# A change to a kernel

A Trainium2 kernel in raw Bass. Each change is traced through the code before it is run; then its result is given, and at the end why.

## The inputs

From the reference program:

~~~python
kernel_name = 'mk_flamingo_gated_d2_seqx_r8_8b44d5'
~~~

The reference program's inputs, by name, type and shape:

~~~text
x: float32 [8, 128, 256]
ctx_2048: float32 [8, 128, 256]
g_xattn: float32 [2]
g_ffn: float32 [2]
L0_xattn_ssm_kernel: float32 [16, 256]
L0_xattn_D: float32 [16]
L0_ffn_gate_w: float32 [32, 256]
L0_ffn_w_gate_up: float32 [32, 256, 352]
L0_ffn_w_down: float32 [32, 176, 256]
L0_ffn_ws_gate_up: float32 [256, 704]
L0_ffn_ws_down: float32 [352, 256]
L1_xattn_encoding: float32 [2, 1, 1, 256, 8]
L1_xattn_Wq: float32 [128, 128]
L1_xattn_bq: float32 [128]
L1_xattn_Wk: float32 [128, 128]
L1_xattn_bk: float32 [128]
L1_xattn_Wv: float32 [128, 128]
L1_xattn_bv: float32 [128]
L1_xattn_Wm: float32 [128, 128]
L1_xattn_bm: float32 [128]
L1_ffn_router_w: float32 [256, 8]
L1_ffn_Wa: float32 [8, 256, 128]
L1_ffn_Wb: float32 [8, 128, 256]
~~~

## The kernel

This version passes the check below. Parts that the changes do not touch are left out, as marked.

~~~python
from contextlib import ExitStack
import concourse.bass as bass
from concourse import mybir
F32 = mybir.dt.float32
BF16 = mybir.dt.bfloat16
I32 = mybir.dt.int32
ALU = mybir.AluOpType
ACT = mybir.ActivationFunctionType
AX = mybir.AxisListType.X
B, S, L = 8, 128, 256
P = 128
LB = L // P
T = B * S
NH, HD = 16, 8
# ... lines 15 to 19 left out
SLOTC = 64
KT0 = E0 * SLOTC // P
SH = 2 * INTER
SHF = [(0, 128), (128, 128), (256, 96)]
# ... lines 24 to 32 stand in the diff
    with es:
        def sb(name, shape, dt=F32):
            return es.enter_context(nc.sbuf_tensor(name, shape, dt))
        def sem(name):
            return es.enter_context(nc.semaphore(name))
# ... lines 38 to 44 stand in the diff
        XNT = CTX[:, :, :].rearrange("p b l -> p (b l)").rearrange("p (k t) -> p k t", k=LB)
        R1 = sb("R1", [P, 8192])
        R2 = sb("R2", [P, 16384])
        V9 = sb("V9", [P, LB, B, NH, HD + 1])
# ... lines 49 to 52 left out
        WG = sb("WG", [P, NRING, LB, 2 * INTER])
        WD = sb("WD", [HI, NRING, 2, L])
        IDF = sb("IDF", [P, P])
# ... lines 56 to 58 left out
        WST = R1[:, 0:512].rearrange("p (w n) -> p w n", w=4)
        WT = sb("WT", [P, 4, P])
        PWT = sb("PWT", [P, 2, P])
        BST = R1[0:6, 512:640]
        BT = sb("BT", [P, 6])
        BVB = sb("BVB", [P, P])
        GW = sb("GW", [E0, L])
        GT = sb("GT", [P, LB, E0])
        RW = sb("RW", [P, LB, E1])
        GR = sb("GR", [P, 4])
        TGT = sb("TGT", [P, 4])
        STT = sb("STT", [P, B, 6])
        MV = sb("MV", [P, B, 2])
        RS = sb("RS", [P, B])
# ... lines 73 to 78 stand in the diff
        ENC = sb("ENC", [P, LB, 2, HD])
        IOT = sb("IOT", [P, CAP], F32)
        RM = sb("RM", [P, B, E0])
        LTG = sb("LTG", [P, NG, NG])
        PS = es.enter_context(nc.psum_tensor("PS", [P, 8, 512], F32))
        def r2(a, n, pat=None, **kw):
            v = R2[:, a:a + n]
            return v.rearrange(pat, **kw) if pat else v
# ... lines 87 to 93 left out
        def rope_views(base):
            return dict(a=base[:, 0:512], b=base[:, 512:1024],
                        parts=base[:, 1024:1792].bitcast(BF16).rearrange("p (s n) -> p s n", s=3))
        KR = rope_views(SA[:, :, :].rearrange("p s n -> p (s n)")[:, 0:1024 + 768])
        EB = SA[:, 2, 0:512].rearrange("p (k f c) -> p k f c", k=LB, f=2)
# ... lines 99 to 114 left out
        SC = small(256).rearrange("p (b e) -> p b e", b=B)
# ... lines 116 to 129 left out
        WS = sb("WS", [P, KT0])
        TH = sb("TH", [P, 2, 256])
        A1 = sb("A1", [P, 512])
        AT = sb("AT", [HI, 2, 2, 2, SLOTC])
# ... lines 134 to 162 stand in the diff
        EQ4 = small4(64).rearrange("p (b e) -> p b e", b=B)
        PF4 = small4(64).rearrange("p (b e) -> p b e", b=B)
        EX4 = small4(64).rearrange("p (b e) -> p b e", b=B)
        C4 = small4(8)
# ... lines 167 to 171 left out
        ld_ctx, ld_x, ld_ssm, ld_w, ld_enc, ld_g, ld_sh = (sem(n) for n in (
            "ld_ctx", "ld_x", "ld_ssm", "ld_w", "ld_enc", "ld_g", "ld_sh"))
        ld_exp = [sem(f"ld_exp{i}") for i in range(NRING)]
        kpad_out, ld_tt, const_ok, kpad_ok = (sem(n) for n in ("kpad_out", "ld_tt", "const_ok", "kpad_ok"))
# ... lines 176 to 179 left out
        kp_pe, kp_free, kp_parts, kp_out = sem("kp_pe"), sem("kp_free"), sem("kp_parts"), sem("kp_out")
        cast_in, cast_out = sem("cast_in"), sem("cast_out")
        enc_ok, f_ok = sem("enc_ok"), sem("f_ok")
        ln_var, ln_pow, ln_ok = sem("ln_var"), sem("ln_pow"), sem("ln_ok")
        ot_pe, ot_x = sem("ot_pe"), sem("ot_x")
        rows_out, zrow_out = sem("rows_out"), sem("zrow_out")
        xt_pe, xt_act = sem("xt_pe"), sem("xt_act")
        lg_pe, ss_ok, ex_ok, selb_ok, pos_pe = (sem(n) for n in ("lg_pe", "ss_ok", "ex_ok", "selb_ok", "pos_pe"))
        sh_pe, sh_th, sh_act = sem("sh_pe"), sem("sh_th"), sem("sh_act")
        oh_ok, oht_pe, oht_ok, ix_pe, ix_ok = (sem(n) for n in ("oh_ok", "oht_pe", "oht_ok", "ix_pe", "ix_ok"))
        xg_in = [sem(f"xg_in{i}") for i in range(4)]
        xb_pe, xb_act, gu_pe, th_ok, at_ok, y_pe, y_ok = (sem(n) for n in (
            "xb_pe", "xb_act", "gu_pe", "th_ok", "at_ok", "y_pe", "y_ok"))
# ... lines 193 to 208 stand in the diff
        def _(sp):
            sp.dma_start(CTX[:, :, :], ctx_in.rearrange("b s l -> s b l")).then_inc(ld_ctx, 16)
            sp.dma_start(KPAD[:, P:P + L], ssm).then_inc(ld_ssm, 16)
            sp.dma_start(DSK[:, :], dskip.rearrange("(h a) -> h a", a=1)).then_inc(ld_ssm, 16)
            sp.dma_start(X[:, :, :], x.rearrange("b s l -> s b l")).then_inc(ld_x, 16)
            sp.wait_ge(kpad_ok, 1)
            sp.dma_start(kpad_d.ap(), KPAD).then_inc(kpad_out, 16)
            sp.wait_ge(kpad_out, 16)
            tap = bass.AP(tensor=kpad_d, offset=1, ap=[[1, P], [P + L, NH], [1, L]])
            sp.dma_start(TT, tap).then_inc(ld_tt, 16)
# ... lines 219 to 221 left out
            for c in range(QC):
                sp.wait_ge(kp_parts, c + 1)
                sp.dma_start(kparts_d.ap().rearrange("s p n -> p s n")[:, :, c * 512:c * 512 + 512],
                             KR["parts"]).then_inc(kp_out, 16)
            sp.wait_ge(ln_ok, 2)
            sp.dma_start(rows_d.ap()[1:T + 1, :].rearrange("(b s) l -> s b l", b=B), XN[:, :, :])\
              .then_inc(rows_out, 16)
            for e in range(NRING, E0):
                sp.wait_ge(y_pe, (e - NRING) // 2 + 1)
                sp.dma_start(WG[:, e % NRING, :, :], wgu[e].rearrange("(k p) f -> p k f", p=P))\
# ... lines 232 to 271 stand in the diff
                  .then_inc(out_dma, 16)
            sp.wait_ge(out_dma, 32)
            sp.wait_ge(zrow_out, 16)
        @block.gpsimd
        def _(pool):
            n = [0]
            def done(ins):
                n[0] += 1
                ins.then_inc(pool_step, 1)
                pool.wait_ge(pool_step, n[0])
            done(pool.memset(IDF[:, :], 0.0))
# ... lines 283 to 317 stand in the diff
                    pool.wait_ge(conv_done, h - 3)
                head = KT[:, :, h * HD:h * HD + HD]
                pool.tensor_tensor(KV[:, h % 4, :].rearrange("p (k j i) -> p k j i", j=HD, i=HD),
                                   head.unsqueeze(3).to_broadcast([P, LB * B, HD, HD]),
# ... lines 322 to 339 left out
                if h == 7:
                    pool.iota(RH[:, :, :, 0], [[P, B], [0, KT0]], base=0, channel_multiplier=0,
                              allow_small_or_imprecise_dtypes=True).then_inc(const_ok, 1)
                    pool.iota(RH[:, :, :, 1], [[0, B], [0, KT0]], base=1, channel_multiplier=1,
                              allow_small_or_imprecise_dtypes=True).then_inc(const_ok, 1)
                    done(pool.memset(SELE[:, :, :], 0.0))
                    for s in range(3):
                        done(pool.affine_select(out=SELE[:, :, :], in_=SELE[:, :, :], compare_op=ALU.not_equal,
                                                fill=1.0, base=-s * E1, pattern=[[-1, E1], [0, P]],
                                                channel_multiplier=1))
                    pool.memset(V9[:, :, :, :, HD:HD + 1], 1.0).then_inc(const_ok, 1)
                if h == 9:
# ... lines 352 to 358 stand in the diff
            for k in range(KT0):
                if k >= 4:
                    pool.wait_ge(xb_pe, k - 3)
# ... lines 362 to 375 stand in the diff
            def job(dst, src):
                act.wait_ge(job_pe, jn[0] + 1)
                act.activation(dst, src, ACT.Copy).then_inc(job_act, 1)
# ... lines 379 to 381 left out
            def casts(parts, a, k, sem_in):
                for s in range(2):
                    act.wait_ge(cast_in, 2 * k + s + 1)
                    act.activation(parts[:, s, :], a, ACT.Copy).then_inc(cast_out, 1)
# ... lines 386 to 402 left out
            def turn_in(base):
                for g in range(4):
                    act.wait_ge(xt_pe, base + g + 1)
                    act.activation(XNT[:, g // 2, (g % 2) * 512:(g % 2) * 512 + 512], bank(6 + g % 2), ACT.Copy)\
                        .then_inc(xt_act, 1)
# ... lines 408 to 419 left out
            for k in range(KT0):
# ... lines 421 to 423 left out
                act.activation(XB[:, k % 2, :, :], PS[:, 1, 0:256], ACT.Copy).then_inc(xb_act, 1)
                act.wait_ge(oht_pe, k + 1)
                act.activation(OHT[:, k, :], PS[:, 6 + k % 2, :].bitcast(BF16), ACT.Copy).then_inc(oht_ok, 1)
# ... lines 427 to 429 left out
                act.activation(TH[0:HI, k % 2, :], PS[0:HI, 2 + k % 2, 0:256], ACT.Tanh, scale=0.5)\
                    .then_inc(th_ok, 1)
# ... lines 432 to 447 stand in the diff
            act.activation(CPT[:, :], PS[0:24, 3, :].bitcast(BF16), ACT.Copy).then_inc(ct_ok, 1)
            for u in range(2 * E1):
                act.wait_ge(cb_pe, u + 1)
                if u >= 2:
                    act.wait_ge(ae_ok, u - 1)
# ... lines 453 to 460 stand in the diff
                if jn[0] >= 2:
# ... lines 462 to 471 left out
            for g in range(4):
                lb, b0 = divmod(4 * g, B)
                job([turn(CR[:, b0 + i, lb, :], i * P) for i in range(4)])
            pe.wait_ge(ln_ok, 1)
            for g in range(4):
                lb, b0 = divmod(4 * g, B)
# ... lines 478 to 484 left out
            def conv(h):
# ... lines 486 to 490 left out
                b0 = 2 + 2 * (h % 2)
                pe.matmul(PS[:, b0, :], TT[:, h, 0:P], KV[:, h % 4, 0:512], start=True, stop=True)
# ... lines 493 to 505 stand in the diff
                for i in range(4):
                    fs.append(lambda bk_, i=i: pe.matmul(PS[:, bk_, i * P:i * P + P],
                                                         CTX[:, b0 + i, lb * P:lb * P + P], WT[:, 1, :],
                                                         start=True, stop=True))
                job(fs)
            for h in range(NH):
                conv(h)
# ... lines 513 to 519 stand in the diff
            for g in range(4):
# ... lines 521 to 525 left out
            def turn_in(base, wait_free):
                for g in range(4):
                    if g >= 2:
                        pe.wait_ge(xt_act, base + g - 1)
                    for i in range(4):
                        t = (g % 2) * 4 + i
                        last = pe.transpose(PS[:, 6 + g % 2, i * P:i * P + P],
                                            XN[:, t, (g // 2) * P:(g // 2) * P + P], IDF[:, :])
                    last.then_inc(xt_pe, 1)
# ... lines 535 to 630 left out
            for b in range(B):
# ... lines 632 to 634 left out
                for k in range(KT0):
                    if b == 0:
                        pe.wait_ge(y_ok, k + 1)
                    for s in range(3):
                        last = pe.matmul(o, OHT[:, k, b * P:b * P + P], Y[:, k, s, :], start=False,
# ... lines 640 to 665 stand in the diff
                    pe.wait_ge(p_ok, G - 1)
# ... lines 667 to 728 stand in the diff
                                     start=(k == 0), stop=(k == 1))
# ... lines 730 to 767 left out
        def _(dve):
            n = [0]
            def done(ins):
                n[0] += 1
                ins.then_inc(dve_step, 1)
# ... lines 773 to 803 stand in the diff
            for k in range(LB):
                ins = dve.tensor_copy(EB[:, k].rearrange("p f (d h) -> p f d h", h=NH),
                                      bc(ENC[:, k], [P, 2, HD, NH], 3))
            ins.then_inc(enc_ok, 1)
            def two(v):
                return v.rearrange("p (b n) -> p b n", b=2)
            def rope(c, R, bias, sem_pe, sem_free, sem_parts, out_wait, cast0, b0):
                dve.wait_ge(sem_pe, c + 1)
                if out_wait:
                    out_wait()
                dve.scalar_tensor_tensor(out=two(R["a"]), in0=two(PS[:, b0, :]), scalar=BT[:, bias:bias + 1],
                                         in1=bc(FQ[:, 0, :], [P, 2, L], 1), op0=ALU.add, op1=ALU.mult)
                dve.scalar_tensor_tensor(out=two(R["b"]), in0=two(PS[:, b0 + 1, :]), scalar=BT[:, bias + 1:bias + 2],
                                         in1=bc(FQ[:, 1, :], [P, 2, L], 1), op0=ALU.add, op1=ALU.mult)\
                    .then_inc(sem_free, 1)
                dve.wait_ge(sem_free, c + 1)
                dve.tensor_tensor(R["a"], R["a"], R["b"], ALU.add).then_inc(cast_in, 1)
                dve.wait_ge(cast_out, 2 * cast0 + 1)
                dve.tensor_tensor(R["a"], R["a"], R["parts"][:, 0, :], ALU.subtract).then_inc(cast_in, 1)
                dve.wait_ge(cast_out, 2 * cast0 + 2)
                dve.tensor_tensor(R["parts"][:, 2, :], R["a"], R["parts"][:, 1, :], ALU.subtract)\
                    .then_inc(sem_parts, 1)
# ... lines 826 to 828 left out
                def w():
                    if c >= 1:
                        dve.wait_ge(kp_out, 16 * c)
# ... lines 832 to 841 left out
            def zmul(h):
                dve.wait_ge(conv_done, h + 1)
                b0 = 2 + 2 * (h % 2)
# ... lines 845 to 858 left out
            for g in range(4):
                dve.wait_ge(ot_pe, g + 1)
                v = X[:, 2 * g:2 * g + 2, :].rearrange("p b l -> p (b l)")
                ins = dve.scalar_tensor_tensor(out=v, in0=PS[:, 2 + g, :], scalar=TGT[:, 0:1], in1=v,
# ... lines 863 to 869 stand in the diff
            done(dve.tensor_reduce(GS, LG.rearrange("p b (g k) -> p b g k", g=NG), AX, ALU.max))
            sh4 = [P, B, NG, NG]
            dve.tensor_tensor(C1, bc(GS, sh4, 2), bc(GS, sh4, 3), ALU.is_gt)
# ... lines 873 to 880 left out
            for b in range(B):
                ins = dve.max(M8[:, b, :], SC[:, b, :])
# ... lines 883 to 965 left out
            for k in range(KT0):
                silu(k)
# ... lines 968 to 986 stand in the diff
                                  AX, ALU.max).then_inc(s_max, 1)
            def maxparts(b):
                dve.wait_ge(s_max, NH * (b + 1))
                if b >= 1:
                    dve.wait_ge(ms_ok, b)
                if b >= 1:
                    dve.wait_ge(mt_pe, b)
                m = MX.rearrange("p h m -> p (h m)")
                done(dve.tensor_scalar(MS[:, 0, :], m, -1.0, None, ALU.mult))
                done(dve.scalar_tensor_tensor(out=MXR, in0=m, scalar=-1.0, in1=MS[:, 0, :], op0=ALU.mult,
# ... lines 997 to 1060 stand in the diff
                                   bc(RS[:, :], s8, 2), ALU.mult))
            for b in range(B):
                ins = dve.max(M84[:, b, :], LG4[:, b, :])
# ... lines 1064 to 1066 left out
            dve.tensor_tensor(LG4, LG4, bc(M84[:, :, 0], s8, 2), ALU.subtract).then_inc(ss4_ok, 1)
# ... lines 1068 to 1119 left out
~~~

## The check

Each version is built for the chip and then run in the instruction-level simulator with its race detector on. The run must end, and the outputs must be finite and agree with the reference within bounds. A version can fail by a data race, a semaphore race, a deadlock, NaN or inf, wrong values, a read of memory that it has not written, or a refusal by the build. The simulator fills memory that was never written with NaN and refuses most reads of bytes that still belong to an earlier tile. The race detector takes semaphore waits and drains, with what follows from them, as order. Queue order serves between TensorE's matmuls and transposes, except in the row-tile case below; on another engine it does not order a compute instruction's write after an earlier compute instruction's read, whatever the distance. It also counts as data races, when nothing orders them, two engines on one PSUM bank and 32-partition quadrant, reads included; two matmuls from different row tiles of one tiling mode into one bank and quadrant; and two Pool instructions in which different Q7 cores both read or both write the same 16 partitions, the cores being counted from each operand's start partition. A wait on an engine's compute instruction covers its earlier compute instructions. Most reads of SBUF or PSUM bytes last written under another tensor's name are refused, padding included.

## Change 1, to the kernel above

~~~diff
--- before.py
+++ after.py
@@ -24,9 +24,10 @@
 NRING = 6
 E1, RANK, TOPK1 = 8, 128, 2
 EPS = 1e-5
-TERMS = [(0, 0), (0, 1), (1, 0), (0, 2), (2, 0), (1, 1)]
-NT = len(TERMS) * HD
+NT = 9 * HD
 SROWS = NT + 3
+UN = NH // 2
+LEAD = 11
 def build(nc, x, ctx_in, g_xattn, g_ffn, ssm, dskip, gate_w, wgu, wdn, wsgu, wsdn, enc,
           wq, bq, wk, bk, wv, bv, wm, bm, rw, wa, wb, out):
     es = ExitStack()
@@ -38,7 +39,7 @@
         kpad_d = nc.dram_tensor("kpad_d", [NH, P + L], F32, kind="Internal")
         rows_d = nc.dram_tensor("rows_d", [T + 1, L], F32, kind="Internal")
         kparts_d = nc.dram_tensor("kparts_d", [3, P, T * 2], BF16, kind="Internal")
-        qparts_d = nc.dram_tensor("qparts_d", [3, P, T * 2], BF16, kind="Internal")
+        qparts_d = nc.dram_tensor("qparts_d", [5, P, T * 2], BF16, kind="Internal")
         X = sb("X", [P, B, L])
         XN = sb("XN", [P, B, L])
         CTX = sb("CTX", [P, B, L])
@@ -73,6 +74,8 @@
         RSA = sb("RSA", [P, B])
         RSB = sb("RSB", [P, B])
         MH = sb("MH", [P, B])
+        NQ = sb("NQ", [P, B])
+        BMG = sb("BMG", [P, 1])
         KPAD = R1[0:NH, 640:640 + P + L]
         DSK = sb("DSK", [NH, 1])
         ZROW = sb("ZROW", [1, L])
@@ -134,29 +137,34 @@
         YR = sb("YR", [P, L])
         THS = R2[:, 8192:8192 + 1024].rearrange("p (s n) -> p s n", s=2)
         A1S = R2[:, 9216:9216 + 512]
-        KST = R1[:, 0:4096].bitcast(BF16).rearrange("p (s h n) -> p s h n", s=2, h=NH)
-        QST = R1[:, 4096:8192].bitcast(BF16).rearrange("p (s h n) -> p s h n", s=2, h=NH)
+        def stacks(r1, r2_):
+            return [r1.bitcast(BF16)[:, i * 4096:i * 4096 + 4096].rearrange("p (h n) -> p h n", h=NH)
+                    for i in range(2)] + [r2_.bitcast(BF16).rearrange("p (h n) -> p h n", h=NH)]
+        KST = stacks(R1[:, 0:4096], r2(8192, 2048))
+        QST = stacks(R1[:, 4096:8192], r2(10240, 2048))
         QR = rope_views(R2[:, 0:1792])
-        PE_ = r2(2048, 2048, "p (s h m n) -> p s h m n", s=2, h=2, m=LB)
-        MX = r2(4096, 32, "p (h m) -> p h m", h=NH)
-        MXR = r2(4128, 32)
-        MS = r2(4160, 48).bitcast(BF16).rearrange("p (s n) -> p s n", s=3)
-        MR = r2(4224, 64).bitcast(BF16)
-        RO = r2(4288, 32, "p (m h) -> p m h", m=LB)
-        ON = r2(4352, 256, "p (m d h) -> p m d h", m=LB, d=HD)
-        OT = r2(4608, 256)
-        TMP = r2(4864, 256)
-        WA = r2(8192, 2048, "p (e k r) -> p e k r", e=E1, k=LB)
-        WB = r2(10240, 2048, "p (e n) -> p e n", e=E1)
+        PX = r2(2048, 4096, "p (s h m n) -> p s h m n", s=4, h=2, m=LB)
+        MX = r2(6144, 32, "p (h m) -> p h m", h=NH)
+        MXR = r2(6176, 32)
+        MS = r2(6208, 48).bitcast(BF16).rearrange("p (s n) -> p s n", s=3)
+        MR = r2(6272, 64).bitcast(BF16)
+        RO = r2(6336, 32, "p (m h) -> p m h", m=LB)
+        ON = r2(6400, 256, "p (m d h) -> p m d h", m=LB, d=HD)
+        OT = r2(6656, 256)
+        TMP = r2(6912, 256)
+        SQ = r2(7168, 256)
+        OTS = r2(12288, 2048, "p (s q n) -> p s q n", s=2, q=NH // 4)
+        V32 = r2(14336, 2048, "p (s m h c) -> p s m h c", s=2, m=LB, h=NH)
+        WGF = WG[:, :, :, :].rearrange("p s k f -> p (s k f)")
+        WA = WGF[:, 0:2048].rearrange("p (e k r) -> p e k r", e=E1, k=LB)
+        WB = WGF[:, 2048:4096].rearrange("p (e n) -> p e n", e=E1)
         CB = r2(12288, 1024, "p (s n) -> p s n", s=2)
         AE = r2(13312, 1024, "p (s n) -> p s n", s=2)
-        SQ = r2(14336, 256)
         b4 = [14592]
         def small4(n):
             a = b4[0]
             b4[0] += n
             return r2(a, n)
-        NQ = small4(8)
         LG4 = small4(64).rearrange("p (b e) -> p b e", b=B)
         M84 = small4(64).rearrange("p (b e) -> p b e", b=B)
         GT4 = small4(64).rearrange("p (b e) -> p b e", b=B)
@@ -193,16 +201,19 @@
         mo_pe, mo_x = sem("mo_pe"), sem("mo_x")
         qp_pe, qp_free, qp_parts = sem("qp_pe"), sem("qp_free"), sem("qp_parts")
         qp_out = [sem(f"qp_out{c}") for c in range(B // 2)]
-        st_in = [sem(f"st_in{s}") for s in range(2)]
+        st_in = [sem(f"st_in{s}") for s in range(3)]
         kst_one = sem("kst_one")
         s_pe, s_max, ms_ok, mt_pe, mr_ok = (sem(n) for n in ("s_pe", "s_max", "ms_ok", "mt_pe", "mr_ok"))
         mrow_in, st_pe, p_ok, pv_pe = (sem(n) for n in ("mrow_in", "st_pe", "p_ok", "pv_pe"))
         on_ok, ont_pe, ot_ok, wm_pe, x3_ok = (sem(n) for n in ("on_ok", "ont_pe", "ot_ok", "wm_pe", "x3_ok"))
+        ots_ok, on_pe, tmp_ok, v32_ok, nq_ok, bmg_ok = (sem(n) for n in (
+            "ots_ok", "on_pe", "tmp_ok", "v32_ok", "nq_ok", "bmg_ok"))
         ld_ab, c_ok, ct_pe, ct_ok, sele_ok = (sem(n) for n in ("ld_ab", "c_ok", "ct_pe", "ct_ok", "sele_ok"))
         ss4_ok, ex4_ok = sem("ss4_ok"), sem("ex4_ok")
         cb_pe, cb_ok, a_pe, ae_ok, o_pe, o_ok, out_dma = (sem(n) for n in (
             "cb_pe", "cb_ok", "a_pe", "ae_ok", "o_pe", "o_ok", "out_dma"))
         QC = B // 2
+        QBANK = (6, 4, 0, 2)
         NJ = 16
         block = es.enter_context(nc.Block())
         @block.sync
@@ -232,40 +243,45 @@
                   .then_inc(ld_exp[e % NRING], 16)
                 sp.dma_start(WD[:, e % NRING, :, :], wdn[e].rearrange("(k p) n -> p k n", p=HI))\
                   .then_inc(ld_exp[e % NRING], 16)
-            sp.wait_ge(mo_x, 4)
+            sp.wait_ge(y_pe, KT0)
             sp.dma_start(WA, wa.rearrange("e (k p) r -> p e k r", p=P)).then_inc(ld_ab, 16)
             sp.dma_start(WB, wb.rearrange("e p n -> p e n")).then_inc(ld_ab, 16)
-            sp.wait_ge(kst_one, 1)
             def stack(b):
-                if b >= 2:
-                    sp.wait_ge(pv_pe, 8 * (b - 1))
-                for r, (qp, kp) in enumerate(TERMS):
-                    rows = slice(r * HD, r * HD + HD)
-                    for dst, src, part in ((KST, kparts_d, kp), (QST, qparts_d, qp)):
-                        sp.dma_start(dst[rows, b % 2, :, :],
-                                     src.ap()[part].rearrange("(d h) (b n) -> d h b n", h=NH, b=B)[:, :, b, :])\
-                          .then_inc(st_in[b % 2], 16)
+                if b >= 3:
+                    sp.wait_ge(pv_pe, (NH // 4) * (b - 2))
+                else:
+                    sp.wait_ge(kst_one, b + 1)
+                for r in range(3):
+                    rows = slice(3 * HD * r, 3 * HD * r + 3 * HD)
+                    for dst, src, part in ((KST, kparts_d, 0), (QST, qparts_d, r)):
+                        sp.dma_start(dst[b % 3][rows, :, :],
+                                     src.ap()[part:part + 3].rearrange("s (d h) (b n) -> (s d) h b n", h=NH, b=B)[:, :, b, :])\
+                          .then_inc(st_in[b % 3], 16)
             def maxrow(b):
                 sp.wait_ge(mr_ok, b + 1)
                 for s in range(3):
-                    sp.dma_start(QST[NT + s:NT + s + 1, b % 2, :, :].rearrange("p h (m n) -> p (h m) n", m=LB),
+                    sp.dma_start(QST[b % 3][NT + s:NT + s + 1, :, :].rearrange("p h (m n) -> p (h m) n", m=LB),
                                  MR[32 * s:32 * s + 32, :]).then_inc(mrow_in, 16)
             for c in range(QC):
                 sp.wait_ge(qp_parts, c + 1)
-                sp.dma_start(qparts_d.ap().rearrange("s p n -> p s n")[:, :, c * 512:c * 512 + 512],
-                             QR["parts"]).then_inc(qp_out[c], 16)
+                cols = slice(c * 512, c * 512 + 512)
+                sp.dma_start(qparts_d.ap().rearrange("s p n -> p s n")[:, 0:3, cols], QR["parts"]).then_inc(qp_out[c], 16)
+                sp.dma_start(qparts_d.ap().rearrange("s p n -> p s n")[:, 3:5, cols], QR["parts"][:, 0:2, :])\
+                  .then_inc(qp_out[c], 16)
                 if c == 0:
                     sp.wait_ge(kp_out, 16 * QC)
-                    sp.wait_ge(qp_out[0], 16)
-                    stack(0)
-                    stack(1)
+                if c < 2:
+                    sp.wait_ge(qp_out[c], 32)
+                    stack(2 * c)
+                    if c == 0:
+                        stack(1)
             maxrow(0)
             for b in range(B):
                 if b + 1 < B:
                     maxrow(b + 1)
-                if b + 2 < B:
-                    sp.wait_ge(qp_out[(b + 2) // 2], 16)
-                    stack(b + 2)
+                if b + 3 < B:
+                    sp.wait_ge(qp_out[(b + 3) // 2], 32)
+                    stack(b + 3)
             for c in range(2):
                 sp.wait_ge(o_ok, 2 * c + 2)
                 sp.dma_start(out.rearrange("b s l -> s b l")[:, 4 * c:4 * c + 4, :], X[:, 4 * c:4 * c + 4, :])\
@@ -283,35 +299,23 @@
             done(pool.affine_select(out=IDF[:, :], in_=IDF[:, :], compare_op=ALU.not_equal, fill=1.0,
                                     base=0, pattern=[[-1, P]], channel_multiplier=1))
             pool.tensor_copy(IDB[:, :], IDF[:, :]).then_inc(const_ok, 1)
-            for i, w in enumerate((wk, wv, wq, wm)):
-                pool.dma_start(WST[:, i, :], w).then_inc(ld_w, 16)
-            half = "(a t s) -> a t s"
-            for i, v in enumerate((bk, bq)):
-                pool.dma_start(BST[2 * i:2 * i + 1, :], v.rearrange("(a n) -> a n", a=1)).then_inc(ld_w, 16)
-                src = v.rearrange(half, t=2, s=NH)
-                dst = BST[2 * i + 1:2 * i + 2, :].rearrange("p (a t s) -> p a t s", t=2, s=NH)
-                for t in range(2):
-                    pool.dma_start(dst[:, :, t, :], src[:, 1 - t, :].rearrange("(o a) s -> o a s", o=1))\
-                        .then_inc(ld_w, 16)
-            pool.dma_start(BST[4:5, :], bv.rearrange("(a n) -> a n", a=1)).then_inc(ld_w, 16)
-            pool.dma_start(BST[5:6, :], bm.rearrange("(a n) -> a n", a=1)).then_inc(ld_w, 16)
-            pool.dma_start(BVB[:, :], bv.partition_broadcast(P)).then_inc(ld_w, 16)
-            pool.dma_start(GW[:, :], gate_w).then_inc(ld_w, 16)
-            pool.dma_start(RW[:, :, :], rw.rearrange("(k p) e -> p k e", p=P)).then_inc(ld_w, 16)
-            for f in range(2):
-                pool.dma_start(ENC[:, :, f, :], enc[f, 0, 0].rearrange("(k p) d -> p k d", p=P)).then_inc(ld_enc, 16)
-            pool.dma_start(GR[:, 0:2], g_xattn.partition_broadcast(P)).then_inc(ld_g, 16)
-            pool.dma_start(GR[:, 2:4], g_ffn.partition_broadcast(P)).then_inc(ld_g, 16)
+            pool.memset(MH[:, :], -0.5).then_inc(const_ok, 1)
             pool.dma_start(SHW[:, :, :], wsgu.rearrange("(k p) f -> p k f", p=P)).then_inc(ld_sh, 16)
             pool.dma_start(SHD[:, 0:2, :], wsdn[0:256, :].rearrange("(k p) n -> p k n", p=P)).then_inc(ld_sh, 16)
             pool.dma_start(SHD[0:96, 2, :], wsdn[256:352, :]).then_inc(ld_sh, 16)
-            pool.memset(MH[:, :], -0.5).then_inc(const_ok, 1)
-            def root():
-                root.k += 1
-                pool.wait_ge(ln_var, root.k)
-                pool.tensor_tensor(RSB[:, :], RSA[:, :], MH[:, :], ALU.pow).then_inc(ln_pow, 1)
-            root.k = 0
-            root()
+            rk = [0]
+            def root(a, z):
+                rk[0] += 1
+                pool.wait_ge(ln_var, rk[0])
+                pool.wait_ge(const_ok, 2)
+                r, v, t = RSB[:, a:z], RSA[:, a:z], RS[:, a:z]
+                done(pool.tensor_tensor(r, v, MH[:, a:z], ALU.pow))
+                done(pool.tensor_tensor(t, r, r, ALU.mult))
+                done(pool.tensor_tensor(t, t, v, ALU.mult))
+                done(pool.tensor_scalar(t, t, -0.5, 1.5, ALU.mult, ALU.add))
+                pool.tensor_tensor(t, t, r, ALU.mult).then_inc(ln_pow, 1)
+                pool.wait_ge(ln_pow, rk[0])
+            root(0, B)
             pool.wait_ge(job_act, 4)
             for h in range(NH):
                 if h >= 4:
@@ -352,7 +356,7 @@
                     pool.memset(OH[:, :, :, CAP:SLOTC], 0.0).then_inc(const_ok, 1)
                     done(pool.memset(ZROW[:, :], 0.0))
                     pool.dma_start(rows_d.ap()[0:1, :], ZROW[:, :]).then_inc(zrow_out, 16)
-            root()
+            root(0, B)
             pool.wait_ge(ix_ok, 1)
             pool.wait_ge(rows_out, 16)
             pool.wait_ge(zrow_out, 16)
@@ -362,14 +366,50 @@
                 pool.indirect_dma_start(XG[:, k % 4, :], None, rows_d.ap(),
                                         bass.IndirectOffsetOnAxis(ap=IX[:, k:k + 1], axis=0))\
                     .then_inc(xg_in[k % 4], 16)
-            root()
             pool.wait_ge(oht_pe, KT0)
             pool.wait_ge(ix_pe, 1)
-            pool.memset(KST[0:64, :, :, :], 1.0).then_inc(kst_one, 1)
-            root()
-            root()
+            for i in range(2):
+                pool.memset(KST[i][64:96, :, :], 1.0).then_inc(kst_one, 1)
+                pool.wait_ge(kst_one, i + 1)
+            for c in range(QC):
+                root(2 * c, 2 * c + 2)
+                if c == QC - 1:
+                    pool.memset(KST[2][64:96, :, :], 1.0).then_inc(kst_one, 1)
+                    pool.wait_ge(kst_one, 3)
+                    done(pool.memset(V32, 0.0))
+            for b in range(B + 1):
+                if b < B:
+                    if b >= 2:
+                        pool.wait_ge(pv_pe, (NH // 4) * (b - 1))
+                    for m in range(LB):
+                        ins = pool.tensor_copy(V32[:, b % 2, m, :, 0:HD + 1], V9[:, m, b, :, :])
+                    ins.then_inc(v32_ok, 1)
+                if b >= 1:
+                    pool.wait_ge(tmp_ok, b)
+                    pool.tensor_tensor(X[:, b - 1, :], X[:, b - 1, :], TMP, ALU.add).then_inc(x3_ok, 1)
+                    root(b - 1, b)
+            root(0, B)
         @block.scalar
         def _(act):
+            for i, w in enumerate((wk, wv, wq, wm)):
+                act.dma_start(WST[:, i, :], w).then_inc(ld_w, 16)
+            half = "(a t s) -> a t s"
+            for i, v in enumerate((bk, bq)):
+                act.dma_start(BST[2 * i:2 * i + 1, :], v.rearrange("(a n) -> a n", a=1)).then_inc(ld_w, 16)
+                src = v.rearrange(half, t=2, s=NH)
+                dst = BST[2 * i + 1:2 * i + 2, :].rearrange("p (a t s) -> p a t s", t=2, s=NH)
+                for t in range(2):
+                    act.dma_start(dst[:, :, t, :], src[:, 1 - t, :].rearrange("(o a) s -> o a s", o=1))\
+                       .then_inc(ld_w, 16)
+            act.dma_start(BST[4:5, :], bv.rearrange("(a n) -> a n", a=1)).then_inc(ld_w, 16)
+            act.dma_start(BST[5:6, :], bm.rearrange("(a n) -> a n", a=1)).then_inc(ld_w, 16)
+            act.dma_start(BVB[:, :], bv.partition_broadcast(P)).then_inc(ld_w, 16)
+            act.dma_start(GW[:, :], gate_w).then_inc(ld_w, 16)
+            act.dma_start(RW[:, :, :], rw.rearrange("(k p) e -> p k e", p=P)).then_inc(ld_w, 16)
+            act.dma_start(GR[:, 0:2], g_xattn.partition_broadcast(P)).then_inc(ld_g, 16)
+            act.dma_start(GR[:, 2:4], g_ffn.partition_broadcast(P)).then_inc(ld_g, 16)
+            for f in range(2):
+                act.dma_start(ENC[:, :, f, :], enc[f, 0, 0].rearrange("(k p) d -> p k d", p=P)).then_inc(ld_enc, 16)
             act.wait_ge(ld_g, 32)
             act.activation(TGT[:, :], GR[:, :], ACT.Tanh).then_inc(act_step, 1)
             jn = [0]
@@ -432,16 +472,54 @@
             for c in range(QC):
                 casts(QR["parts"], QR["a"], QC + c, None)
             sc = 1.0 / float(HD) ** 0.5
+            act.wait_ge(bmg_ok, 1)
+            def exps(G):
+                act.wait_ge(st_pe, G + 1)
+                if G >= 4:
+                    act.wait_ge(pv_pe, (G - 4) // 2 + 1)
+                act.activation(PX[:, G % 4].rearrange("p h m n -> p (h m n)"),
+                               PS[:, 2 * (G % 2):2 * (G % 2) + 2, :].rearrange("p a n -> p (a n)"),
+                               ACT.Exp, scale=sc).then_inc(p_ok, 1)
+            def heads4(Q):
+                b, q = divmod(Q, NH // 4)
+                act.wait_ge(pv_pe, Q + 1)
+                if b >= 2:
+                    act.wait_ge(on_pe, 2 * b - 2)
+                act.activation(OTS[:, b % 2, q, :], PS[:, 6, 0:L], ACT.Copy).then_inc(ots_ok, 1)
+            def turned(b):
+                act.wait_ge(ont_pe, b + 1)
+                if b >= 1:
+                    act.wait_ge(wm_pe, b)
+                act.activation(OT, PS[:, 7, 0:L], ACT.Copy).then_inc(ot_ok, 1)
+            def gated(b):
+                act.wait_ge(wm_pe, b + 1)
+                if b >= 1:
+                    act.wait_ge(x3_ok, b)
+                act.activation(TMP, PS[:, 7, L:2 * L], ACT.Identity, bias=BMG[:, 0:1], scale=TGT[:, 1:2])\
+                    .then_inc(tmp_ok, 1)
+            def xturned(b):
+                act.wait_ge(xt_pe, 4 + b + 1)
+                act.activation(XNT[:, :, b * P:b * P + P], PS[:, 7, 0:L].rearrange("p (k t) -> p k t", k=LB), ACT.Copy)\
+                    .then_inc(xt_act, 1)
+                if b >= 1:
+                    act.wait_ge(nq_ok, b)
+                act.activation(SQ, XN[:, b, :], ACT.Square, accum_out=NQ[:, b:b + 1]).then_inc(nq_ok, 1)
             for b in range(B):
-                for g in range(NH // 2):
-                    G = b * (NH // 2) + g
-                    act.wait_ge(st_pe, G + 1)
-                    if G >= 2:
-                        act.wait_ge(pv_pe, G - 1)
-                    act.activation(PE_[:, G % 2].rearrange("p h m n -> p (h m n)"),
-                                   PS[:, 2 * (G % 2):2 * (G % 2) + 2, :].rearrange("p a n -> p (a n)"),
-                                   ACT.Exp, scale=sc).then_inc(p_ok, 1)
-            turn_in(4)
+                for g in range(UN):
+                    exps(b * UN + g)
+                    if g % 2 == 0 and b * UN + g > 0:
+                        heads4((b * UN + g) // 2 - 1)
+                    if b >= 2 and g == 0:
+                        xturned(b - 2)
+                    if b >= 1 and g == 3:
+                        turned(b - 1)
+                    if b >= 1 and g == 4:
+                        gated(b - 1)
+            heads4(B * NH // 4 - 1)
+            xturned(B - 2)
+            turned(B - 1)
+            gated(B - 1)
+            xturned(B - 1)
             act.wait_ge(ss4_ok, 1)
             act.activation(EX4, LG4, ACT.Exp).then_inc(ex4_ok, 1)
             act.wait_ge(ct_pe, 1)
@@ -453,8 +531,6 @@
                 act.activation(CB[:, u % 2, :], bank(6 + u % 2), ACT.Copy).then_inc(cb_ok, 1)
         @block.tensor
         def _(pe):
-            def f32r(v):
-                return v
             pe.wait_ge(const_ok, 1)
             jn = [0]
             def job(parts, waits=()):
@@ -493,13 +569,12 @@
                 pe.matmul(PS[:, b0 + 1, :], TT[:, h, P:L], KV[:, h % 4, 0:512], start=True, stop=False)
                 pe.matmul(PS[:, b0 + 1, :], TT[:, h, 0:P], KV[:, h % 4, 512:1024], start=False, stop=True)\
                     .then_inc(conv_done, 1)
-            def rope_mm(c, w, src, k0, sem_pe, sem_free, b0):
-                if c >= 1:
+            def rope_mm(c, w, src, sem_pe, sem_free, b0):
+                if c >= 1 and sem_free is not None:
                     pe.wait_ge(sem_free, c)
                 rhs = src[:, 2 * c:2 * c + 2, :].rearrange("p b n -> p (b n)")
                 pe.matmul(PS[:, b0, :], WT[:, w, :], rhs, start=True, stop=True)
                 pe.matmul(PS[:, b0 + 1, :], PWT[:, w // 2, :], rhs, start=True, stop=True).then_inc(sem_pe, 1)
-            vj = [0]
             def vproj(g):
                 lb, b0 = divmod(4 * g, B)
                 fs = []
@@ -513,7 +588,7 @@
                 if h == 1:
                     pe.wait_ge(f_ok, 4)
                 if 1 <= h and h % 3 == 1 and h // 3 < QC:
-                    rope_mm(h // 3, 0, CTX, 0, kp_pe, kp_free, 6)
+                    rope_mm(h // 3, 0, CTX, kp_pe, kp_free, 6)
                 if h >= 1 and h % 3 == 2 and h // 3 < 4:
                     vproj(h // 3)
             pe.wait_ge(ol_done, NH)
@@ -640,26 +715,30 @@
                                          stop=(k == KT0 - 1 and s == 2))
                 if b % 2 == 1:
                     last.then_inc(mo_pe, 1)
-            pe.wait_ge(ln_ok, 3)
-            for c in range(QC):
-                rope_mm(c, 2, XN, QC, qp_pe, qp_free, 6)
+                    if b >= 3:
+                        pe.wait_ge(ln_ok, 2 + b // 2)
+                        rope_mm(b // 2 - 1, 2, XN, qp_pe, None, QBANK[b // 2 - 1])
+            pe.wait_ge(ln_ok, 2 + QC)
+            rope_mm(QC - 1, 2, XN, qp_pe, None, QBANK[QC - 1])
             pe.wait_ge(qp_free, QC)
             def smax(H):
                 b, h = divmod(H, NH)
                 if h == 0:
-                    pe.wait_ge(st_in[b % 2], 16 * 2 * len(TERMS) * (b // 2 + 1))
+                    pe.wait_ge(st_in[b % 3], 16 * 6 * (b // 3 + 1))
                 if H >= 2:
                     pe.wait_ge(s_max, H - 1)
                 for m in range(LB):
-                    last = pe.matmul(PS[:, 4 + H % 2, m * L:m * L + L], QST[0:NT, b % 2, h, m * P:m * P + P],
-                                     KST[0:NT, b % 2, h, :], start=True, stop=True)
+                    last = pe.matmul(PS[:, 4 + H % 2, m * L:m * L + L], QST[b % 3][0:NT, h, m * P:m * P + P],
+                                     KST[b % 3][0:NT, h, :], start=True, stop=True)
                 last.then_inc(s_pe, 1)
             def maxturn(b):
                 pe.wait_ge(ms_ok, b + 1)
+                if b >= 2:
+                    pe.wait_ge(tmp_ok, b - 1)
                 pe.transpose(PS[0:96, 7, 0:64].bitcast(BF16), MS.rearrange("p s n -> p (s n)"), IDB[:, :])\
                     .then_inc(mt_pe, 1)
             def scores(G):
-                b, g = divmod(G, NH // 2)
+                b, g = divmod(G, UN)
                 if g == 0:
                     pe.wait_ge(mrow_in, 48 * (b + 1))
                 if G >= 2:
@@ -667,62 +746,84 @@
                 for hh in range(2):
                     for m in range(LB):
                         last = pe.matmul(PS[:, 2 * (G % 2) + hh, m * L:m * L + L],
-                                         KST[0:SROWS, b % 2, 2 * g + hh, m * P:m * P + P],
-                                         QST[0:SROWS, b % 2, 2 * g + hh, :], start=True, stop=True)
+                                         KST[b % 3][0:SROWS, 2 * g + hh, m * P:m * P + P],
+                                         QST[b % 3][0:SROWS, 2 * g + hh, :], start=True, stop=True)
                 last.then_inc(st_pe, 1)
-            def values(G):
-                b, g = divmod(G, NH // 2)
-                pe.wait_ge(p_ok, G + 1)
-                if g == 0 and b >= 1:
-                    pe.wait_ge(on_ok, b)
-                for hh in range(2):
-                    h = 2 * g + hh
-                    for n in range(LB):
-                        for m in range(LB):
-                            c = (n * NH + h) * (HD + 1)
-                            last = pe.matmul(PS[:, 6, c:c + HD + 1], PE_[:, G % 2, hh, m, n * P:n * P + P],
-                                             V9[:, m, b, h, :], start=(m == 0), stop=(m == 1))
+            def values(Q):
+                b, q = divmod(Q, NH // 4)
+                pe.wait_ge(p_ok, 2 * Q + 2)
+                if q == 0:
+                    pe.wait_ge(v32_ok, b + 1)
+                if Q >= 1:
+                    pe.wait_ge(ots_ok, Q)
+                for m in range(LB):
+                    for j in range(4):
+                        last = pe.matmul(PS[32 * j:32 * j + 32, 6, 0:L], V32[:, b % 2, m, 4 * q + j, :],
+                                         PX[:, (2 * Q + j // 2) % 4, j % 2, m, :], start=(m == 0), stop=(m == 1))
                 last.then_inc(pv_pe, 1)
+            def back(b, n):
+                pe.wait_ge(ots_ok, (NH // 4) * (b + 1))
+                if n == 1:
+                    pe.wait_ge(on_ok, 2 * b + 1)
+                elif b >= 2:
+                    pe.wait_ge(xt_act, 4 + b - 1)
+                if n == 0 and b + 1 < B:
+                    pe.wait_ge(mr_ok, b + 2)
+                for q in range(NH // 4):
+                    last = pe.transpose(PS[:, 7, q * P:q * P + P], OTS[:, b % 2, q, n * P:n * P + P], IDF[:, :])
+                last.then_inc(on_pe, 1)
             def outturn(b):
-                pe.wait_ge(on_ok, b + 1)
-                pe.wait_ge(mr_ok, min(b + 2, B))
-                if b >= 1:
-                    pe.wait_ge(x3_ok, b)
+                pe.wait_ge(on_ok, 2 * b + 2)
                 for n in range(LB):
                     last = pe.transpose(PS[:, 7, n * P:n * P + P], ON[:, n].rearrange("p d h -> p (d h)"), IDF[:, :])
                 last.then_inc(ont_pe, 1)
             def project(b):
                 pe.wait_ge(ot_ok, b + 1)
                 pe.matmul(PS[:, 7, 256:512], WT[:, 3, :], OT, start=True, stop=True).then_inc(wm_pe, 1)
-            for h in range(NH):
-                smax(h)
-            maxturn(0)
+            def xturn(b):
+                pe.wait_ge(ln_ok, 3 + QC + b)
+                if b + 2 < B:
+                    pe.wait_ge(mr_ok, b + 3)
+                if b == B - 1:
+                    pe.wait_ge(tmp_ok, B)
+                for k in range(LB):
+                    last = pe.transpose(PS[:, 7, k * P:k * P + P], XN[:, b, k * P:k * P + P], IDF[:, :])
+                last.then_inc(xt_pe, 1)
+            q = list(range(B * NH))
+            for _ in range(2 * LEAD):
+                smax(q.pop(0))
+                if q[0] == NH:
+                    maxturn(0)
             for b in range(B):
-                nxt = b + 1 < B
-                q = [(b + 1) * NH + h for h in range(NH)] if nxt else []
-                for g in range(NH // 2):
-                    G = b * (NH // 2) + g
+                for g in range(UN):
+                    G = b * UN + g
                     scores(G)
-                    for _ in range(3):
+                    for _ in range(2):
                         if q:
                             smax(q.pop(0))
-                    if g == 1 and b >= 1:
-                        outturn(b - 1)
-                    if g >= 1:
-                        values(G - 1)
-                    if g == 2 and b >= 1:
-                        project(b - 1)
-                    if g == 6 and nxt:
-                        if b >= 1:
-                            pe.wait_ge(x3_ok, b)
+                    if g == 5 and b + 1 < B:
                         maxturn(b + 1)
-                values(b * (NH // 2) + NH // 2 - 1)
+                    if g % 2 == 0 and G > 0:
+                        values(G // 2 - 1)
+                    if g == 0 and b >= 2:
+                        xturn(b - 2)
+                    if b >= 1:
+                        if g == 1:
+                            back(b - 1, 0)
+                        if g == 2:
+                            back(b - 1, 1)
+                        if g == 3:
+                            outturn(b - 1)
+                        if g == 4:
+                            project(b - 1)
+            values(B * NH // 4 - 1)
+            xturn(B - 2)
+            back(B - 1, 0)
+            back(B - 1, 1)
             outturn(B - 1)
             project(B - 1)
-            pe.wait_ge(ln_ok, 4)
-            pe.wait_ge(x3_ok, B)
-            turn_in(4, None)
-            pe.wait_ge(xt_act, 8)
+            xturn(B - 1)
+            pe.wait_ge(xt_act, 4 + B)
             for b in range(B):
                 for k in range(LB):
                     last = pe.matmul(PS[:, 2, b * E1:b * E1 + E1], XNT[:, k, b * P:b * P + P], RW[:, k, :],
@@ -773,31 +874,33 @@
                 dve.wait_ge(dve_step, n[0])
             def bc(v, shape, axis):
                 return v.unsqueeze(axis).to_broadcast(shape)
-            def layernorm(k):
-                for b in range(B):
+            lk = [0]
+            def stats(bs):
+                for b in bs:
                     ins = dve.bn_stats(STT[:, b, :], X[:, b, :])
                 done(ins)
-                for b in range(B):
+                for b in bs:
                     ins = dve.bn_aggr(MV[:, b, :], STT[:, b, :])
                 done(ins)
-                dve.tensor_scalar(RSA[:, :], MV[:, :, 1], EPS, None, ALU.add).then_inc(ln_var, 1)
-                dve.wait_ge(ln_pow, k)
-                done(dve.tensor_tensor(RS[:, :], RSB[:, :], RSB[:, :], ALU.mult))
-                done(dve.tensor_tensor(RS[:, :], RS[:, :], RSA[:, :], ALU.mult))
-                done(dve.tensor_scalar(RS[:, :], RS[:, :], -0.5, 1.5, ALU.mult, ALU.add))
-                done(dve.tensor_tensor(RS[:, :], RS[:, :], RSB[:, :], ALU.mult))
-                for b in range(B):
+                dve.tensor_scalar(RSA[:, bs[0]:bs[-1] + 1], MV[:, bs[0]:bs[-1] + 1, 1], EPS, None, ALU.add)\
+                    .then_inc(ln_var, 1)
+            def apply(bs):
+                lk[0] += 1
+                dve.wait_ge(ln_pow, lk[0])
+                for b in bs:
                     ins = dve.tensor_scalar(XN[:, b, :], X[:, b, :], MV[:, b, 0:1], RS[:, b:b + 1],
                                             ALU.subtract, ALU.mult)
                 ins.then_inc(ln_ok, 1)
+            def layernorm(bs=range(B)):
+                stats(bs)
+                apply(bs)
             dve.wait_ge(ld_ctx, 16)
             dve.tensor_copy(CR, CTX[:, :, :].rearrange("p b (k n) -> p b k n", k=LB)[:, :, :, ::-1]).then_inc(cr_ok, 1)
             done(dve.memset(KPAD[:, 0:P], 0.0))
             dve.wait_ge(ld_ssm, 32)
             dve.tensor_tensor(KPAD[:, P:P + 1], KPAD[:, P:P + 1], DSK[:, :], ALU.add).then_inc(kpad_ok, 1)
             dve.wait_ge(ld_x, 16)
-            dve.wait_ge(const_ok, 2)
-            layernorm(1)
+            layernorm()
             dve.wait_ge(ld_enc, 32)
             even = ENC[:, :, 1, :].rearrange("p k (a t) -> p k a t", t=2)[:, :, :, 0]
             done(dve.tensor_scalar(even, even, -1.0, None, ALU.mult))
@@ -863,7 +966,7 @@
                                                op0=ALU.mult, op1=ALU.add)
                 ins.then_inc(ot_x, 1)
             dve.wait_ge(ot_x, 4)
-            layernorm(2)
+            layernorm()
             dve.wait_ge(lg_pe, 1)
             dve.wait_ge(const_ok, 10)
             done(dve.tensor_copy(LG.rearrange("p b e -> p (b e)"), PS[:, 0, 0:256]))
@@ -968,19 +1071,22 @@
                 if k >= 1:
                     yout(k - 1)
             yout(KT0 - 1)
-            for g in range(4):
+            def qrope(c):
+                def w():
+                    if c >= 1:
+                        dve.wait_ge(qp_out[c - 1], 32)
+                rope(c, QR, 2, qp_pe, qp_free, qp_parts, w, QC + c, QBANK[c])
+            dve.wait_ge(rows_out, 16)
+            dve.tensor_scalar(BMG[:, :], BT[:, 5:6], TGT[:, 1:2], None, ALU.mult).then_inc(bmg_ok, 1)
+            for g in range(QC):
                 dve.wait_ge(mo_pe, g + 1)
                 v = X[:, 2 * g:2 * g + 2, :].rearrange("p b l -> p (b l)")
                 dve.scalar_tensor_tensor(out=v, in0=PS[:, g, :], scalar=TGT[:, 2:3], in1=v,
                                          op0=ALU.mult, op1=ALU.add).then_inc(mo_x, 1)
-            dve.wait_ge(mo_x, 4)
-            dve.wait_ge(rows_out, 16)
-            layernorm(3)
+                dve.wait_ge(mo_x, g + 1)
+                layernorm(range(2 * g, 2 * g + 2))
             for c in range(QC):
-                def w():
-                    if c >= 1:
-                        dve.wait_ge(qp_out[c - 1], 16)
-                rope(c, QR, 2, qp_pe, qp_free, qp_parts, w, QC + c, 6)
+                qrope(c)
             def rowmax(H):
                 dve.wait_ge(s_pe, H + 1)
                 dve.tensor_reduce(MX[:, H % NH, :], PS[:, 4 + H % 2, :].rearrange("p (m n) -> p m n", m=LB),
@@ -997,64 +1103,54 @@
                                               op1=ALU.subtract))
                 done(dve.tensor_copy(MS[:, 1, :], MXR))
                 dve.tensor_tensor(MS[:, 2, :], MXR, MS[:, 1, :], ALU.subtract).then_inc(ms_ok, 1)
+            def maxcopy(b):
                 dve.wait_ge(mt_pe, b + 1)
                 if b >= 1:
                     dve.wait_ge(mrow_in, 48 * b)
                 dve.tensor_copy(MR[0:96, :], PS[0:96, 7, 0:64].bitcast(BF16)).then_inc(mr_ok, 1)
-            def normal(b):
-                dve.wait_ge(pv_pe, (NH // 2) * (b + 1))
-                if b >= 1:
+            def normal(b, m):
+                dve.wait_ge(on_pe, 2 * b + m + 1)
+                if b >= 1 and m == 0:
                     dve.wait_ge(ont_pe, b)
-                o = PS[:, 6, 0:LB * NH * (HD + 1)].rearrange("p (m h d) -> p m h d", m=LB, h=NH)
-                done(dve.reciprocal(RO, o[:, :, :, HD]))
-                for m in range(LB):
-                    ins = dve.tensor_tensor(ON[:, m], o[:, m, :, 0:HD].rearrange("p h d -> p d h"),
-                                            bc(RO[:, m, :], [P, HD, NH], 1), ALU.mult)
-                ins.then_inc(on_ok, 1)
-            def turned(b):
-                dve.wait_ge(ont_pe, b + 1)
-                if b >= 1:
-                    dve.wait_ge(wm_pe, b)
-                dve.tensor_copy(OT, PS[:, 7, 0:256]).then_inc(ot_ok, 1)
-            def residual(b):
-                dve.wait_ge(wm_pe, b + 1)
-                if b >= 1:
-                    dve.wait_ge(x3_ok, b)
-                done(dve.tensor_scalar(TMP, PS[:, 7, 256:512], BT[:, 5:6], TGT[:, 1:2], ALU.add, ALU.mult))
-                dve.tensor_tensor(X[:, b, :], X[:, b, :], TMP, ALU.add).then_inc(x3_ok, 1)
-            for h in range(NH):
-                rowmax(h)
-            maxparts(0)
+                o = PS[:, 7, :].rearrange("p (h c) -> p h c", h=NH)
+                done(dve.reciprocal(RO[:, m, :], o[:, :, HD]))
+                dve.tensor_tensor(ON[:, m], o[:, :, 0:HD].rearrange("p h d -> p d h"),
+                                  bc(RO[:, m, :], [P, HD, NH], 1), ALU.mult).then_inc(on_ok, 1)
+            q = list(range(B * NH))
+            for _ in range(2 * LEAD):
+                rowmax(q.pop(0))
+                if q[0] == NH:
+                    maxparts(0)
+                    maxcopy(0)
             for b in range(B):
-                q = [(b + 1) * NH + h for h in range(NH)] if b + 1 < B else []
-                for g in range(NH // 2):
-                    for _ in range(3):
+                for g in range(UN):
+                    if g == 5 and b + 1 < B:
+                        maxparts(b + 1)
+                    for _ in range(2):
                         if q:
                             rowmax(q.pop(0))
-                    if g == 0 and b >= 1:
-                        normal(b - 1)
-                    if g == 1 and b >= 1:
-                        turned(b - 1)
-                    if g == 2 and b >= 1:
-                        residual(b - 1)
-                    if g == 6 and b + 1 < B:
-                        maxparts(b + 1)
-            normal(B - 1)
-            turned(B - 1)
-            residual(B - 1)
+                    if g == 5 and b + 1 < B:
+                        maxcopy(b + 1)
+                    if b >= 1:
+                        if g == 1:
+                            normal(b - 1, 0)
+                        if g == 2:
+                            normal(b - 1, 1)
+                        if g == 6:
+                            dve.wait_ge(x3_ok, b)
+                            stats([b - 1])
+                        if g == 7:
+                            apply([b - 1])
+            normal(B - 1, 0)
+            normal(B - 1, 1)
             dve.wait_ge(x3_ok, B)
-            layernorm(4)
-            dve.wait_ge(ln_ok, 4)
-            for b in range(B):
-                done(dve.tensor_tensor_reduce(SQ, XN[:, b, :], XN[:, b, :], 1.0, 0.0, ALU.mult, ALU.add,
-                                              NQ[:, b:b + 1]))
-            done(dve.tensor_scalar(NQ, NQ, 1e-24, None, ALU.max))
-            dve.tensor_copy(RSA[:, :], NQ).then_inc(ln_var, 1)
-            dve.wait_ge(ln_pow, 5)
-            done(dve.tensor_tensor(RS[:, :], RSB[:, :], RSB[:, :], ALU.mult))
-            done(dve.tensor_tensor(RS[:, :], RS[:, :], NQ, ALU.mult))
-            done(dve.tensor_scalar(RS[:, :], RS[:, :], -0.5, 1.5, ALU.mult, ALU.add))
-            done(dve.tensor_tensor(RS[:, :], RS[:, :], RSB[:, :], ALU.mult))
+            stats([B - 1])
+            apply([B - 1])
+            dve.wait_ge(nq_ok, B)
+            dve.wait_ge(ln_ok, 2 + QC + B)
+            dve.tensor_scalar(RSA[:, :], NQ[:, :], 1e-24, None, ALU.max).then_inc(ln_var, 1)
+            lk[0] += 1
+            dve.wait_ge(ln_pow, lk[0])
             dve.wait_ge(lg_pe, 2)
             s8 = [P, B, E1]
             done(dve.tensor_tensor(LG4, PS[:, 2, 0:64].rearrange("p (b e) -> p b e", b=B),
~~~

### Trace

1. Hunks in order.
- Constants: TERMS becomes 9 terms, NT = 72, SROWS = 75, UN = 8, LEAD = 11.
- DRAM and small tiles: qparts_d has 5 planes; BMG is new, and NQ, a view of R2 before, gets its own `sb` tensor.
- Layout: KST and QST get three slots (R1 plus R2 8192..12288). PX, MX, MS and the rest move inside R2 2048..7424. OTS is at 12288, V32 at 14336, WA and WB alias WG.
- Semaphores: three st_in; new ots_ok, on_pe, tmp_ok, v32_ok, nq_ok, bmg_ok; QBANK.
- SP: the WA wait, stack, maxrow and the qparts loop.
- Pool: Newton root, KST memsets, V32 copies, residual.
- ACT: weight loads, exps, heads4, turned, gated, xturned.
- PE: early rope_mm, column-tiled values, back, xturn.
- DVE: layernorm split, qrope, normal, the last norm.

2. Are the 9 terms right? `src.ap()[part:part + 3]` with q parts r..r+2 of [p0,p1,p2,p0,p1] against k parts 0..2 gives, for r = 0, 1, 2, all nine pairs. Merging (s d) is regular: s steps 128 rows, d steps 16 rows and counts 8. Rows 0..71 are data; rows 72..74 of KST stay 1.0 from the memset of 64:96, and maxrow fills the same QST rows. The K range is therefore written.

3. Does WA fit in WG? SHF sums to 352 = 2*INTER, so WG holds 6*2*352 = 4224 words, and WA plus WB take 4096. `sp.wait_ge(y_pe, KT0)` follows every gate/up matmul that reads WG. Same tensor name, so that access stands.

4. Slot reuse: stack(3) waits `pv_pe` 4, which is batch 0 complete. st_in takes 6*16 = 96 per use, matching `16 * 6 * (b // 3 + 1)`. Could maxrow(b+1) increments satisfy the wait for maxrow(b)? maxcopy(b+1) waits `mrow_in` 48*(b+1) before mr_ok rises, so they cannot.

5. Could stack(2) hang SP at c = 1? It needs kst_one 3, which Pool raises after root(6, 8), and that needs only DVE's fourth group. DVE runs all four groups before qrope(0). No cycle arises.

6. Root counts: 1, 2, four groups to 6, eight batches to 14, last 15, on both Pool and DVE. ln_ok runs 1, 2, 3..6, 7..14; xturn(b) waits 7 + b. These agree. The memsets starting at partition 64 are each followed by a kst_one wait, so no later Pool instruction with other cores overlaps them.

7. Rope banks 6, 4, 0, 2: rope_mm(2) writes banks 0 and 1 after ln_ok 5, past DVE's reads of mo banks 0..2. rope_mm(3) waits ln_ok 6. `pe.wait_ge(qp_free, QC)` comes before smax and scores reuse them.

8. Lookahead: 22 heads are issued first. Before g = 5 of batch b, DVE has popped 22 + 16b + 10 = 16(b+2), exactly the heads maxparts(b+1) needs. Head 48 comes at G = 13; stack(3) needs values(3), issued at G = 8. Progress continues. On Pool, the copy for b = 3 follows root(1, 2), whose stats come at DVE batch 2, g = 6; values(12) needs it only at G = 26.

9. values(Q): four column tiles, 32 partitions each, in bank 6; each accumulates in its own quadrant, and the Trainium skill states that groups in different quadrants of a bank are independent. Reuse of bank 6 waits `ots_ok` Q. PX slot reuse waits `(G - 4) // 2 + 1`, which is the reader of slot G - 4.

10. Bank 7 now has five users: maxturn (0:64), back (0:512), outturn (0:256), project (256:512) and xturn (0:256). Its readers are DVE maxcopy and normal, and ACT turned, gated and xturned. Does back(b, 0) wait for all earlier readers? maxcopy(b+1) is covered by `pe.wait_ge(mr_ok, b + 2)`. gated(b-1) is covered through maxturn(b+1), which waits `tmp_ok` b. The xturned reader remains.

11. PE order in iteration b: at g = 0, `xturn(b - 2)`; at g = 1, `back(b - 1, 0)`. So back(b') comes straight after xturn(b' - 1). The earlier turn_in leaves xt_act at 4, and xturned(i) raises it to 5 + i. Waiting for xturned(b' - 1) takes xt_act >= 4 + b'. The code is `elif b >= 2: pe.wait_ge(xt_act, 4 + b - 1)`, one less, and for b' = 1 there is no xt_act wait.

12. First trip, iteration b = 2. At G = 16 PE issues values(7), then xturn(0) into bank 7 columns 0:256, raising xt_pe to 5. At G = 17 it issues scores(17) (waits p_ok 16), two smax (wait s_max), then back(1, 0), which waits ots_ok 8 and mr_ok 3 and transposes into bank 7 columns 0:512.
On ACT the order is exps(16), heads4(7), xturned(0), exps(17). ots_ok 8 is raised by heads4(7), which is before xturned(0). p_ok 16 is raised by exps(15), earlier still. mr_ok 3 comes from DVE in batch 1, g = 5.

13. Can another route order PE after the xturned(0) read? The s_max waits lead to DVE rowmax, and DVE in this stretch waits only s_pe and on_pe, never xt_act or nq_ok; its stats wait x3_ok at g = 6, later. No path exists. back(1, 0) writes `PS[:, 7, q * P:q * P + P]` while ACT reads `PS[:, 7, 0:L]`: same bytes, same bank, all quadrants. The Trainium skill says a TensorE write against a ScalarE read on one bank and quadrant collides, and that nothing but a semaphore orders the engines.

14. A middle trip, b' = 4: the wait is xt_act 7, but xturned(3) raises it to 8. The last, b' = 7: the wait is 10; xturn(6) directly precedes back(7, 0), and xturned(6) raises 11. The gap recurs on every trip, with values at stake as well, since back may overwrite columns before ACT copies them.

15. The remaining places: back(b, 1) waits on_ok 2b+1, outturn waits 2b+2, project waits ot_ok b+1. xturn(b) at iteration b+2 g = 0 follows maxturn(b+2), and `mr_ok` b+3 covers that; gated(b) is covered through tmp_ok b+1 in that maxturn. The final xturn(B - 1) waits tmp_ok B. BMG carries bm times the gate, so the residual is the same sum.

16. Ranking: the only fault found is the missing order between ACT's xturned(b-1) read of bank 7 and PE's back(b, 0) write, first met at b = 1. Wrong values could follow from it, but the detector would see the unordered pair as soon as it occurs. The forecast is a data race on PSUM bank 7.

Verdict before the run: it fails with a data race (chance of passing: 4 in 100).

### Result

The version failed with a data race.

~~~text
PsumBankConflict: PSUM bank conflict (core 0): PE WRITE(PS) and the earlier Activation READ(PS) both use PSUM bank 7, partitions 0-31, and nothing orders them: the earlier instruction is Activation instruction #139 and engine PE is only synchronized with Activation instructions through #138.
Prior Instruction I-953 : ACT Activation wait:S[xt_pe]>=5 out=[dt.float32@CTX_set:[[2048, 128], [1024, 2], [1, 128]]] in=[dt.float32@PS_set+3584:[[4096, 128], [1, 256]], 0, 1, 0] func=ActivationFunctionType.Copy  update:S[xt_act]++1
Current Instruction I-3122 :  PE Matmult wait:S[mr_ok]>=3 out=[dt.float32@PS_set+3584:[[4096, 128], [1, 128]]] in=[dt.float32@IDF_set:[[128, 128], [1, 128]], dt.float32@R2_set+13312:[[16384, 128], [1, 128]]] start_tensor_calc=True stop_tensor_calc=True is_transpose=True tile_size=(128, 128) tile_position=(0, 0) 
~~~

## Trying a fix

Step 11 found it. Activation instruction #139, waiting xt_pe >= 5, is xturned(0); the PE write behind mr_ok >= 3 is the first transpose of back(1, 0), in bank 7. The repair needs xt_act >= 4 + b from b = 1 on; the other printed bank 7 handovers hold.

~~~diff
--- before.py
+++ after.py
@@ -766,6 +766,6 @@
                 if n == 1:
                     pe.wait_ge(on_ok, 2 * b + 1)
-                elif b >= 2:
-                    pe.wait_ge(xt_act, 4 + b - 1)
+                elif b >= 1:
+                    pe.wait_ge(xt_act, 4 + b)
                 if n == 0 and b + 1 < B:
                     pe.wait_ge(mr_ok, b + 2)
~~~

back(1, 0) now waits xt_act 5, raised by xturned(0), and back(7, 0) waits 11, raised by xturned(6). Each awaited xturn precedes its back on PE, and ACT reaches the matching copy after exps and heads4 whose producers are already issued, so no cycle arises. The main risk is a second fault behind the first, in the R2 overlays or the left-out tail. The printed waits for batch slots, roots and bank 7 hold, which favours a pass. Chance of passing: 80 in 100.

The patched version passed the check.

The run confirms that `xt_act` 4 + b orders each `back(b, 0)` after `xturned(b - 1)` for the check; the patched version was not run on a chip. The patch cures the fault and adds no order beyond that read: for b = 1 to 7, `xturn(b - 1)` is the last `xt_pe` increment before `back(b, 0)`. It gives up the unsafe overlap of those two, and keeps the rest of the change.

## Why change 1 failed

The rule, from the message and the Trainium skill's PSUM page: two engines on one bank and quadrant need a semaphore between them. Before the change ACT did not touch bank 7 while the attention batches ran; its `turn_in(4)` came after them, with PE waiting `ln_ok` 4 and `x3_ok` B first.

A chip would be harmed if the two overlap: that page gives TensorE writes against ScalarE reads as PSUM_COLLISION with wrong read data, and `back` also overwrites the columns.

The trace in hindsight. Steps 11 to 13 decided it: the wait one too low, and absent for b' = 1.

One slip in step 13: "DVE in this stretch waits only s_pe and on_pe". `normal(1, 0)` there also waits `ont_pe` 1, by `if b >= 1 and m == 0`. That is a PE semaphore, so the finding stands.

Steps 10 and 15 cover `gated` through a later `maxturn`, which does not exist for `back(7, 0)` and `xturn(6)`. There `xturn(6)` waits `ln_ok` 13, which DVE raises after `x3_ok` 7, and Pool raises that after `tmp_ok` 7. The conclusion holds by that route.

The base of 4 for `xt_act` rested on a `turn_in` call that is left out; the removed `turn_in(4)` and the old wait for `xt_act` 8 after it agree with it. The recurrences at b' = 4 and b' = 7 (waits 7 and 10, needed 8 and 11) recount correctly, but the failing run stopped before them; the patched version passed with all of them mended.

To carry over. When a new producer such as `xturn` joins a PSUM bank shared by several engines, list the bank's uses in PE issue order and check for each write that its waits, directly or through another engine, cover the last access before it by each other engine, the first trip included.
